# A change to a kernel

A Trainium2 kernel in Tile for eight cores. Each change is traced through the code before it is run; then its result is given, and at the end why.

## The inputs

From the reference program:

~~~python
kernel_name = 'mk_adj_ffn_d1_adj_r2_7227b1'
~~~

The reference program's inputs, by name, type and shape, before any split over the cores:

~~~text
x: bfloat16 [1354, 256]
adj: bfloat16 [1354, 1354]
L0_gnn_Wq: bfloat16 [256, 256]
L0_gnn_bq: bfloat16 [256]
L0_gnn_Wk: bfloat16 [256, 256]
L0_gnn_bk: bfloat16 [256]
L0_gnn_Wv: bfloat16 [256, 256]
L0_gnn_bv: bfloat16 [256]
L0_ffn_router_w: bfloat16 [256, 8]
L0_ffn_router_b: bfloat16 [8]
L0_ffn_w1: bfloat16 [8, 256, 512]
L0_ffn_b1: bfloat16 [8, 512]
L0_ffn_wg: bfloat16 [8, 512, 512]
L0_ffn_bg: bfloat16 [8, 512]
L0_ffn_wv: bfloat16 [8, 512, 512]
L0_ffn_bv: bfloat16 [8, 512]
L0_ffn_w2: bfloat16 [8, 512, 256]
L0_ffn_b2: bfloat16 [8, 256]
~~~

## The kernel

This version passes the check below.

~~~python
import concourse.bass as bass
from concourse import mybir
BF = mybir.dt.bfloat16
F16 = mybir.dt.float16
F32 = mybir.dt.float32
U32 = mybir.dt.uint32
ALU = mybir.AluOpType
ACT = mybir.ActivationFunctionType
AX = mybir.AxisListType
N = 1354
D = 256
H = 512
E = 8
QP = 85
NQ = 2 * QP
CH = [(0, 510), (510, 510), (1020, 334)]
KG = ((0, 6), (6, 12), (12, 16))
ALL8 = ("core_a", "core_b", "hbm")
FP = 1024 + 16
NWARM = 7
ROWS = (29, 30, 31)
ORDER = """
os:0/V mm/T0 os:1/V oa:0/V ol:0/A wx:0/T1 wx:1/T2 oa:1/V ol:1/A oe:0/A on:0/V by/T3 oe:1/A on:1/V bx/T4 qx:0/T5 we:1/A
qx:1/T6 qe:0/A be/A bf/V fb:0/T7 we:0/V bk/T2 me/A qe:1/V sx/P sh/P bg/A fm:0:1:0/T3 fm:0:1:1/T tm:1/T1 fo:0:1/V
fm:0:0:0/T5 fm:0:0:1/T fx:0/V te:1/V tm:0/T4 te:0/A fo:0:0/V fm:1:1:0/T6 S:0:2/T0 mx:0:2/V S:0:0/T2 mx:0:0/V sd:0/P
S:0:1/T3 S:1:0/T7 mx:0:1/V nm:0/V S:1:2/T1 ex:0:0/A mx:1:0/V mx:1:2/V S:1:1/T4 mx:1:1/V xb:0/P ex:0:1/A fm:1:1:1/T rw/P
pt:0:0/T5 ex:0:2/A wt/T0 po:0:0/V nm:1/V ex:1:0/A ex:1:1/A pt:0:1/T2 po:0:1/V za:0/V pt:0:2/T3 po:0:2/V pv:0:0/T7
pv:0:1/T pv:0:2/T wo/V ex:1:2/A pt:1:0/T1 ov:0/V po:1:0/V pt:1:1/T4 zb:0/V za:1/V pt:1:2/T5 po:1:1/A pr:0/T2 ad:0/V
po:1:2/A zb:1/V bs:0/V ba:0/V fo:1:1/A pv:1:0/T3 pv:1:1/T xb:1/P ra:0/A rb:0/A pv:1:2/T fb:1/T0 ov:1/V pr:1/T7 sl/A
fm:1:0:0/T1 fx:1/V n2:0/V ad:1/V t2:0/T4 tb:0/A bs:1/V ba:1/V fm:1:0:1/T fo:1:0/V gv:0:0/T5 gv:3:0/T2 ra:1/P tf:0/A
si:0:0/A si:3:0/A gv:7:0/T6 si:7:0/A rb:1/P n2:1/V gv:4:0/T3 am:7:0/V gv:1:0/T0 si:4:0/A si:1:0/A rm:0/T7 rc:0/V
gv:5:0/T4 am:3:0/V si:5:0/A am:4:0/V t2:1/T1 tb:1/A tf:1/A gv:6:0/T6 am:0:0/V gv:2:0/T7 am:5:0/V gv:2:1/T2 si:6:0/A
rt:0/V gv:3:1/T3 si:2:1/A si:3:1/A rm:1/T5 si:2:0/A am:1:0/V am:6:0/V am:2:1/V rc:1/V am:3:1/V gv:12:2/T1 si:12:2/A
gv:6:1/T4 si:6:1/A rt:1/V am:2:0/V gv:4:1/T0 ra_/V rh/A am:12:2/V gv:10:2/T6 gv:13:2/T2 si:10:2/A si:4:1/A rb_/V
gv:7:1/T5 am:6:1/V gv:15:2/T3 gv:8:2/T7 gv:0:1/T1 rc_/V am:10:2/V rd_/V sd:1/P si:7:1/A gv:11:2/T4 am:7:1/V gv:14:2/T6
re_/V si:13:2/A am:13:2/V w2/P rf_/V si:0:1/A si:8:2/A am:4:1/V gv:9:2/T5 si:15:2/A si:14:2/A rm_/P rg_/V gm:0:0/T2
go:0:0/A am:0:1/V am:8:2/V ga:7:0/P gt:0/T0 gu:0/V gm:1:0/T1 go:1:0/A am:14:2/V ga:6:0/V gm:1:1/T7 go:1:1/A gm:0:1/T0
gv:5:1/T2 gv:1:1/T6 gb:0/T1 y2:6:0/T go:0:1/A y2:7:0/T si:5:1/A ga:1:0/V y2:1:0/T si:1:1/A si:11:2/A am:15:2/V si:9:2/A
ga:15:2/V gt:1/T7 gu:1/V ga:4:1/V gv:17:2/T3 ga:3:0/P gv:19:2/T0 si:19:2/A gv:21:2/T7 am:5:1/V si:17:2/A am:1:1/V
gv:23:2/T2 si:23:2/A ga:2:1/P ga:0:0/V am:9:2/V am:11:2/V ga:12:2/P y2:12:0/T am:17:2/V y2:0:0/T am:23:2/V ga:13:2/P
ga:9:2/P gv:30:2/T6 ga:10:2/V si:30:2/A am:19:2/V gv:27:2/T5 am:30:2/V ga:11:2/P y2:15:0/T gb:1/T4 ga:14:2/P y2:9:0/T
gv:29:2/T3 y2:12:1/T gv:31:2/T2 gv:20:2/T0 y2:11:0/T ga:8:2/P y2:4:1/T y2:8:1/T y2:14:0/T si:27:2/A si:29:2/A gv:28:2/T6
ga:4:0/V y2:8:0/T am:27:2/V si:31:2/A ga:17:2/V ga:27:2/V y2:27:0/T gv:22:2/T5 am:29:2/V si:21:2/A am:21:2/V ga:23:2/P
y2:10:1/T ga:19:2/V y2:17:1/T si:28:2/A ga:5:1/P ga:6:1/P y2:13:0/T ga:30:2/P am:31:2/V am:28:2/V ga:1:1/V ga:21:2/V
ga:28:2/V gv:25:2/T3 ga:31:2/P si:20:2/A ga:2:0/P am:20:2/V gv:24:2/T7 si:22:2/A am:22:2/V si:24:2/A am:24:2/V y2:10:0/T
y2:3:0/T gv:16:2/T2 y2:30:0/T y2:23:0/T y2:19:1/T ga:0:1/V gv:26:2/T6 y2:13:1/T y2:21:0/T ga:22:2/V y2:15:1/T y2:31:0/T
y2:23:1/T si:25:2/A am:25:2/V y2:28:0/T si:16:2/A si:26:2/A ga:29:2/P y2:29:0/T am:26:2/V y2:1:1/T gv:18:2/T0 y2:4:0/T
ga:24:2/V ga:3:1/P y2:3:1/T ga:5:0/P y2:17:0/T y2:5:0/T y2:28:1/T y2:24:0/T ga:26:2/V y2:9:1/T y2:22:0/T ga:7:1/P
y2:19:0/T am:16:2/V y2:22:1/T y2:6:1/T ga:20:2/P si:18:2/A am:18:2/V y2:21:1/T ga:25:2/P y2:2:0/T y2:26:0/T ga:16:2/V
ga:18:2/V y2:25:0/T y2:20:0/T y2:20:1/T y2:16:0/T y2:18:0/T y2:25:1/T y2:7:1/T y2:24:1/T y2:5:1/T y2:16:1/T fa:0/A
y2:27:1/T y2:0:1/T y2:14:1/T fp:0/T5 y2:18:1/T y2:26:1/T y2:11:1/T y2:2:1/T fa:1/A fc:0/V y2:29:1/T7 y2:30:1/T y2:31:1/T
fp:1/T fc:1/V ft:0/P ft:1/P
"""
def input_shard_spec():
    s = {}
    for k in ("w1", "wg", "wv"):
        s["L0_ffn_" + k] = (ALL8, None, None)
    for k in ("b1", "bg", "bv"):
        s["L0_ffn_" + k] = (ALL8, None)
    return s
def kernel(tc, ins, outs):
    nc = tc.nc
    groups = [list(range(8))]
    with tc.sbuf_pool(name="sb", bufs=1) as sb, tc.psum_pool(name="ps", bufs=1) as pp:
        fall = [sb.tile([128, 8, FP], BF, name=f"fall{h}") for h in range(2)]
        finr = [sb.tile([QP, 8, D], BF, name=f"finr{q}") for q in range(2)]
        xTa = sb.tile([128, 8, 2 * NQ], F16, name="xTa")
        xha = sb.tile([QP, 8, 2 * D], F16, name="xha")
        with tc.collective(replica_groups=groups, shared_outs=[fall[0][:], fall[1][:], finr[0][:], finr[1][:], xTa[:], xha[:]], sems=6) as cc:
            with tc.manual_schedule():
                body(nc, tc, cc, sb, pp, fall, finr, xTa, xha, ins, outs)
def body(nc, tc, cc, sb, pp, fall, finr, xTa, xha, ins, outs):
    bank = []
    def psum(shape, dt, name):
        return pp.tile(shape, dt, name=name, tag=f"b{bank.pop(0)}", bufs=1)
    x = ins["x"]
    xo = sb.tile([QP, 2, D], BF, name="xo")
    wq = sb.tile([128, 2, D], BF, name="wq")
    wk = sb.tile([128, 2, D], BF, name="wk")
    wv_a = sb.tile([128, 2, D], BF, name="wva")
    adj = sb.tile([QP, 2, N], BF, name="adj")
    w1 = sb.tile([128, 2, H], BF, name="w1")
    wg = [sb.tile([128, 4, D], BF, name=f"wg{h}") for h in range(2)]
    wv = [sb.tile([128, 4, D], BF, name=f"wv{h}") for h in range(2)]
    w2 = sb.tile([128, 2, E, 2, D], BF, name="w2")
    rw = sb.tile([128, 2, E], BF, name="rw")
    rb = sb.tile([QP, E], BF, name="rb")
    b2 = sb.tile([128, D], BF, name="b2")
    bvb = sb.tile([QP, D], BF, name="bvb")
    warm = sb.tile([128, 512], BF, name="warm")
    brow = sb.tile([12, 128], BF, name="brow")
    bqr = sb.tile([2, 128], BF, name="bqr")
    bqT = sb.tile([128, 2], BF, name="bqT")
    id32 = sb.tile([128, 128], F32, name="id32")
    id16 = sb.tile([128, 128], F16, name="id16")
    idb = sb.tile([128, 128], BF, name="idb")
    SA = sb.tile([QP, 2, N], F32, name="SA")
    eps = sb.tile([128, 1], F32, name="eps")
    nhalf = sb.tile([128, 1], F32, name="nhalf")
    mvo = sb.tile([QP, 2, 2], F32, name="mvo")
    rso = sb.tile([QP, 2], F32, name="rso")
    xqh = sb.tile([QP, 2, D], F16, name="xqh")
    xqT = sb.tile([128, 2, NQ], F16, name="xqT")
    m16 = sb.tile([128, 2, D], F16, name="m16")
    bT = sb.tile([128, 12], BF, name="bT")
    bqk = sb.tile([128, 2], F32, name="bqk")
    tT = sb.tile([128, 2, NQ], F16, name="tT")
    st = sb.tile([QP, 4, 6], F32, name="st")
    w1T = sb.tile([128, 4, D], BF, name="w1T")
    fsend = [sb.tile([128, FP], BF, name=f"fsend{h}") for h in range(2)]
    wvT = sb.tile([128, 2, D], F16, name="wvT")
    xbv = sb.tile([QP, 2, D], F32, name="xbv")
    rwf = sb.tile([128, 2, E], F32, name="rwf")
    rbf = sb.tile([QP, E], F32, name="rbf")
    mx = sb.tile([QP, 2, 3], F32, name="mx")
    nmx = sb.tile([QP, 2], F32, name="nmx")
    zc = sb.tile([QP, 2, 3], F32, name="zc")
    rz = sb.tile([QP, 2], F32, name="rz")
    P = [sb.tile([QP, N], F16, name=f"P{qi}") for qi in range(2)]
    PT = [sb.tile([QP, 16, QP], F16, name=f"PT{qi}") for qi in range(2)]
    OT = [sb.tile([128, 2, QP], F16, name=f"OT{qi}") for qi in range(2)]
    x1 = sb.tile([QP, 2, D], F32, name="x1")
    x2 = sb.tile([QP, 2, D], F32, name="x2")
    x2Tb = sb.tile([128, 2, NQ], BF, name="x2Tb")
    x2Tf = sb.tile([128, 2, NQ], F32, name="x2Tf")
    mv2 = sb.tile([QP, 2, 2], F32, name="mv2")
    rs2 = sb.tile([QP, 2], F32, name="rs2")
    g16 = sb.tile([QP, 2, 128], BF, name="g16")
    gT = sb.tile([128, NQ], BF, name="gT")
    gbc = sb.tile([128, E, NQ], BF, name="gbc")
    a0 = sb.tile([128, 32, NQ], BF, name="a0")
    a1 = sb.tile([128, 32, NQ], BF, name="a1")
    def own_rows(eng):
        pid = eng.partition_id()
        return eng.snap(nc.s_assert_within(pid * NQ - ((pid + 1) // 8) * (8 * NQ - N), 0, N - NQ))
    nc.scalar.dma_start(out=xo[:], in_=x[bass.ds(own_rows(nc.scalar), NQ), :].rearrange("(q p) d -> p q d", q=2))
    for j, k in enumerate(("b1", "bg", "bv")):
        nc.scalar.dma_start(out=brow[4 * j:4 + 4 * j, :], in_=ins["L0_ffn_" + k].rearrange("a (k p) -> (a k) p", p=128))
    nc.scalar.preload_act_table_set("natural_log_exp_and_others")
    nc.sync.dma_start(out=wq[:], in_=ins["L0_gnn_Wq"].rearrange("(k p) d -> p k d", p=128))
    nc.sync.dma_start(out=wk[:], in_=ins["L0_gnn_Wk"].rearrange("(k p) d -> p k d", p=128))
    nc.sync.dma_start(out=w1[:], in_=ins["L0_ffn_w1"][0].rearrange("(k p) f -> p k f", p=128))
    adj_rows = own_rows(nc.sync)
    wsrc = {k: ins["L0_ffn_" + k][0].rearrange("(k p) (h f) -> h p k f", p=128, h=2) for k in ("wg", "wv")}
    nc.sync.dma_start(out=wg[0][:], in_=wsrc["wg"][0])
    nc.sync.dma_start(out=wv[0][:], in_=wsrc["wv"][0])
    nc.sync.dma_start(out=adj[:], in_=ins["adj"][bass.ds(adj_rows, NQ), :].rearrange("(q p) d -> p q d", q=2))
    nc.sync.dma_start(out=wg[1][:], in_=wsrc["wg"][1])
    w2v = ins["L0_ffn_w2"].rearrange("e (h k p) d -> h p e k d", p=128, k=2)
    nc.vector.memset(warm[:], 0.0)
    nc.vector.memset(g16[:], 0.0)
    nc.vector.memset(b2[:], 0.0)
    bank.append("7")
    ps_warm = psum([128, 512], F32, "ps_warm")
    for _ in range(NWARM):
        nc.tensor.matmul(ps_warm[:], lhsT=warm[:, :128], rhs=warm[:], start=True, stop=True)
    nc.gpsimd.memset(id32[:], 0.0)
    nc.gpsimd.affine_select(out=id32[:], in_=id32[:], compare_op=ALU.not_equal, fill=1.0, base=0, pattern=[[-1, 128]], channel_multiplier=1)
    nc.gpsimd.tensor_copy(idb[:], id32[:])
    nc.gpsimd.tensor_copy(id16[:], id32[:])
    nc.gpsimd.dma_start(out=bqr[:], in_=ins["L0_gnn_bq"].rearrange("(k p) -> k p", p=128))
    for h in range(2):
        nc.gpsimd.memset(fsend[h][:, 1024 + 8:], 0.0)
    nc.vector.memset(eps[:], 1e-5)
    nc.vector.memset(nhalf[:], -0.5)
    engs = {"T": nc.tensor, "V": nc.vector, "A": nc.scalar, "P": nc.gpsimd}
    def copy(eng, dst, src):
        if eng is nc.scalar:
            nc.scalar.copy(dst, src)
        else:
            eng.tensor_copy(dst, src)
    ps = {}
    lap = 8 * NQ - N
    def os(eng, q):
        nc.vector.bn_stats(out=st[:, q, :], in_=xo[:, q, :])
    def oa(eng, q):
        nc.vector.bn_aggr(out=mvo[:, q, :], in_=st[:, q, :])
    def ol(eng, q):
        nc.scalar.activation(rso[:, q:q + 1], mvo[:, q, 1:2], ACT.Ln, bias=eps[:QP, :])
    def oe(eng, q):
        nc.scalar.activation(rso[:, q:q + 1], rso[:, q:q + 1], ACT.Exp, scale=-0.5)
    def on(eng, q):
        nc.vector.tensor_scalar(out=xqh[:, q, :], in0=xo[:, q, :], scalar1=mvo[:, q, 0:1], scalar2=rso[:, q:q + 1], op0=ALU.subtract, op1=ALU.mult)
    def qx(eng, q):
        ps["q", q] = psum([128, 2, QP + 1], F16, f"ps_q{q}")
        for k in range(2):
            nc.tensor.transpose(ps["q", q][:, k, :QP], xqh[:, q, k * 128:(k + 1) * 128], id16[:QP, :QP])
    def qe(eng, q):
        copy(eng, xqT[:, :, q * QP:(q + 1) * QP], ps["q", q][:, :, :QP])
    def gather(out, mine, sem):
        inc = cc.remote_dma_broadcast_einops(out, mine, remote_sem=cc.sems[sem], repeat="R p f -> S p R f")
        cc.wait_inc(cc.sems[sem], inc, acquire=[out])
    def sx(eng):
        gather(xTa[:], xqT[:].rearrange("p k t -> p (k t)"), 4)
    def sh(eng):
        gather(xha[:], xqh[:].rearrange("p q d -> p (q d)"), 5)
        nc.gpsimd.memset(wv[1][:, 0, 0:1], 0.0)
        nc.sync.dma_start(out=wv[1][:], in_=wsrc["wv"][1])
        nc.sync.dma_start(out=wv_a[:], in_=ins["L0_gnn_Wv"].rearrange("(k p) d -> p k d", p=128))
        nc.sync.dma_start(out=bvb[:], in_=ins["L0_gnn_bv"][:].unsqueeze(0).to_broadcast([QP, D]))
        nc.sync.dma_start(out=rw[:], in_=ins["L0_ffn_router_w"].rearrange("(k p) e -> p k e", p=128))
        nc.sync.dma_start(out=rb[:], in_=ins["L0_ffn_router_b"][:].unsqueeze(0).to_broadcast([QP, E]))
        nc.sync.dma_start(out=b2[:E, :], in_=ins["L0_ffn_b2"][:, :])
    def mm(eng):
        ps["m"] = psum([128, 2, D], F32, "ps_m")
        for dh in range(2):
            for ok in range(2):
                nc.tensor.matmul(ps["m"][:, dh, :], lhsT=wq[:, ok, dh * 128:(dh + 1) * 128], rhs=wk[:, ok, :], start=(ok == 0), stop=(ok == 1))
    def me(eng):
        if eng is nc.scalar:
            nc.scalar.activation(m16[:], ps["m"][:], ACT.Copy, scale=1.0 / 32.0)
        else:
            nc.vector.tensor_scalar(out=m16[:], in0=ps["m"][:], scalar1=1.0 / 32.0, scalar2=None, op0=ALU.mult)
    def wx(eng, j):
        ps["w1", j] = psum([128, 2, D], BF, f"ps_w1{j}")
        for hk in range(2):
            for dk in range(2):
                nc.tensor.transpose(ps["w1", j][:, hk, dk * 128:(dk + 1) * 128], w1[:, dk, (2 * j + hk) * 128:(2 * j + hk + 1) * 128], idb[:])
    def we(eng, j):
        copy(eng, w1T[:, 2 * j:2 * j + 2, :], ps["w1", j][:])
    def bx(eng):
        ps["bq"] = psum([128, 2], BF, "ps_bqT")
        nc.tensor.transpose(ps["bq"][:], bqr[:], idb[:2, :2])
    def be(eng):
        copy(eng, bqT[:], ps["bq"][:])
    def by(eng):
        ps["b"] = psum([128, 12], BF, "ps_b")
        nc.tensor.transpose(ps["b"][:], brow[:], idb[:12, :12])
    def bf(eng):
        copy(eng, bT[:], ps["b"][:])
    def bk(eng):
        ps["bk"] = psum([128, 2], F32, "ps_bk")
        for dh in range(2):
            for ok in range(2):
                nc.tensor.matmul(ps["bk"][:, dh:dh + 1], lhsT=wk[:, ok, dh * 128:(dh + 1) * 128], rhs=bqT[:, ok:ok + 1], start=(ok == 0), stop=(ok == 1))
    def bg(eng):
        nc.scalar.activation(bqk[:], ps["bk"][:], ACT.Copy, scale=1.0 / 32.0)
    def tm(eng, dh):
        ps["t", dh] = psum([128, NQ], F32, f"ps_t{dh}")
        for dk in range(2):
            nc.tensor.matmul(ps["t", dh][:], lhsT=m16[:, dk, dh * 128:(dh + 1) * 128], rhs=xqT[:, dk, :], start=(dk == 0), stop=(dk == 1))
    def te(eng, dh):
        if eng is nc.scalar:
            nc.scalar.activation(tT[:, dh, :], ps["t", dh][:], ACT.Identity, bias=bqk[:, dh:dh + 1])
        else:
            nc.vector.tensor_scalar(out=tT[:, dh, :], in0=ps["t", dh][:], scalar1=bqk[:, dh:dh + 1], scalar2=None, op0=ALU.add)
    def fb(eng, h):
        ps["bf", h] = psum([128, 4], F32, f"ps_bf{h}")
        for j, w in enumerate((wg, wv)):
            for f2 in range(2):
                col = 2 * j + f2
                for hk in range(4):
                    nc.tensor.matmul(ps["bf", h][:, col:col + 1], lhsT=w[h][:, hk, f2 * 128:(f2 + 1) * 128], rhs=bT[:, hk:1 + hk], start=(hk == 0), stop=(hk == 3))
    def fx(eng, h):
        bo = fsend[h][:, 1024:].bitcast(F32)
        for j in range(2):
            nc.vector.tensor_tensor(out=bo[:, 2 * j:2 * j + 2], in0=ps["bf", h][:, 2 * j:2 * j + 2], in1=bT[:, 4 + 4 * j + 2 * h:6 + 4 * j + 2 * h], op=ALU.add)
    def fm(eng, h, dk, j):
        if j == 0:
            ps["f", h, dk] = psum([128, 2, D], F32, f"ps_f{h}{dk}")
        for hk in range(4):
            nc.tensor.matmul(ps["f", h, dk][:, j, :], lhsT=w1T[:, hk, dk * 128:(dk + 1) * 128], rhs=(wg, wv)[j][h][:, hk, :], start=(hk == 0), stop=(hk == 3))
    def fo(eng, h, dk):
        copy(eng, fsend[h][:, dk * 512:(dk + 1) * 512], ps["f", h, dk][:].rearrange("p j f -> p (j f)"))
    def w2_load(h):
        nc.gpsimd.memset(w2[:, h, 0, 0, 0:1], 0.0)
        for ft in range(2):
            nc.sync.dma_start(out=w2[:, h, :, ft, :], in_=w2v[h][:, :, ft, :])
    def sd(eng, h):
        inc = cc.remote_dma_broadcast_einops(fall[h][:].bitcast(U32), fsend[h][:].bitcast(U32), remote_sem=cc.sems[h], repeat="R p f -> S p R f")
        cc.wait_inc(cc.sems[h], inc, acquire=[fall[h][:]])
        if h == 0:
            w2_load(0)
    def w2_(eng):
        w2_load(1)
    def xb(eng, q):
        nc.gpsimd.tensor_tensor(out=xbv[:, q, :], in0=bvb[:], in1=xo[:, q, :], op=ALU.add)
    def rw_(eng):
        nc.gpsimd.tensor_copy(rwf[:], rw[:])
        nc.gpsimd.tensor_copy(rbf[:], rb[:])
    def S_(eng, q, c):
        c0, cw = CH[c]
        ps["S", q, c] = psum([QP, 512], F32, f"S{q}{c}")
        for c0, r0, r1, w in ((0, 0, 3, NQ),) if c == 0 else ((0, 3, 6, NQ),) if c == 1 else ((0, 6, 7, NQ - lap), (NQ - lap, 7, 8, NQ)):
            for k in range(2):
                out = ps["S", q, c][:, c0:c0 + (r1 - r0) * w].rearrange("p (r t) -> p r t", t=w)
                nc.tensor.matmul(out, lhsT=tT[:, k, q * QP:(q + 1) * QP], rhs=xTa[:, r0:r1, k * NQ:k * NQ + w], start=(k == 0), stop=(k == 1))
    def mx_(eng, q, c):
        c0, cw = CH[c]
        nc.vector.tensor_tensor_reduce(out=SA[:, q, c0:c0 + cw], in0=ps["S", q, c][:, :cw], in1=adj[:, q, c0:c0 + cw], scale=2.0, scalar=-3.0e38, op0=ALU.add, op1=ALU.max, accum_out=mx[:, q, c:c + 1])
    def nm(eng, q):
        nc.vector.tensor_reduce(out=nmx[:, q:q + 1], in_=mx[:, q, :], axis=AX.X, op=ALU.max, negate=True)
    def ex(eng, q, c):
        c0, cw = CH[c]
        nc.scalar.activation(P[q][:, c0:c0 + cw], SA[:, q, c0:c0 + cw], ACT.Exp, bias=nmx[:, q:q + 1], accum_out=zc[:, q, c:c + 1])
    def key_tile(i):
        r, j = divmod(i, 2)
        return r, j, (NQ * r if r < 7 else N - NQ) + QP * j, QP - lap if i == 13 else QP
    def pt(eng, q, g):
        i0, i1 = KG[g]
        ps["p", q, g] = psum([QP, 6, QP + 1], F16, f"ps_p{q}{g}")
        for i in range(i0, i1):
            k0 = key_tile(i)[2]
            nc.tensor.transpose(ps["p", q, g][:, i - i0, :QP], P[q][:, k0:k0 + QP], id16[:QP, :QP])
    def po(eng, q, g):
        i0, i1 = KG[g]
        copy(eng, PT[q][:, i0:i1, :], ps["p", q, g][:, :i1 - i0, :QP])
    def pv(eng, q, g):
        if g == 0:
            ps["o", q] = psum([128, 2, QP], F32, f"ps_o{q}")
        for i in range(*KG[g]):
            r, j, _, kp = key_tile(i)
            for dh in range(2):
                d0 = j * D + dh * 128
                nc.tensor.matmul(ps["o", q][:, dh, :], lhsT=xha[:kp, r, d0:d0 + 128], rhs=PT[q][:kp, i, :], start=(i == 0 and dh == 0), stop=(i == 15 and dh == 1))
    def ov(eng, q):
        copy(eng, OT[q][:], ps["o", q][:])
    def za(eng, q):
        nc.vector.reduce_sum(out=rz[:, q:q + 1], in_=zc[:, q, :], axis=AX.X)
    def zb(eng, q):
        nc.vector.reciprocal(rz[:, q:q + 1], rz[:, q:q + 1])
    def wt(eng):
        ps["wv"] = psum([128, 2, D], BF, "ps_wv")
        for ok in range(2):
            for dh in range(2):
                nc.tensor.transpose(ps["wv"][:, dh, ok * 128:(ok + 1) * 128], wv_a[:, ok, dh * 128:(dh + 1) * 128], idb[:])
    def wo(eng):
        copy(eng, wvT[:], ps["wv"][:])
    def pr(eng, q):
        ps["a", q] = psum([QP, D], F32, f"ps_a{q}")
        for dh in range(2):
            nc.tensor.matmul(ps["a", q][:], lhsT=OT[q][:, dh, :], rhs=wvT[:, dh, :], start=(dh == 0), stop=(dh == 1))
    def ad(eng, q):
        nc.vector.scalar_tensor_tensor(out=x1[:, q, :], in0=ps["a", q][:], scalar=rz[:, q:q + 1], in1=xbv[:, q, :], op0=ALU.mult, op1=ALU.add)
    def bs(eng, q):
        nc.vector.bn_stats(out=st[:, 2 + q, :], in_=x1[:, q, :])
    def ba(eng, q):
        nc.vector.bn_aggr(out=mv2[:, q, :], in_=st[:, 2 + q, :])
    def ra(eng, q):
        if eng is nc.scalar:
            nc.scalar.activation(rs2[:, q:q + 1], mv2[:, q, 1:2], ACT.Ln, bias=eps[:QP, :])
        else:
            nc.gpsimd.tensor_tensor(out=rs2[:, q:q + 1], in0=mv2[:, q, 1:2], in1=eps[:QP, :], op=ALU.add)
    def rb_(eng, q):
        if eng is nc.scalar:
            nc.scalar.activation(rs2[:, q:q + 1], rs2[:, q:q + 1], ACT.Exp, scale=-0.5)
        else:
            nc.gpsimd.tensor_tensor(out=rs2[:, q:q + 1], in0=rs2[:, q:q + 1], in1=nhalf[:QP, :], op=ALU.pow)
    def sl(eng):
        nc.scalar.preload_act_table(ACT.Silu)
    def n2(eng, q):
        nc.vector.tensor_scalar(out=x2[:, q, :], in0=x1[:, q, :], scalar1=mv2[:, q, 0:1], scalar2=rs2[:, q:q + 1], op0=ALU.subtract, op1=ALU.mult)
    def t2(eng, q):
        ps["2", q] = psum([128, 2, QP], F32, f"ps_2{q}")
        for k in range(2):
            nc.tensor.transpose(ps["2", q][:, k, :], x2[:, q, k * 128:(k + 1) * 128], id32[:QP, :QP])
    def tb(eng, q):
        copy(eng, x2Tb[:, :, q * QP:(q + 1) * QP], ps["2", q][:])
    def tf(eng, q):
        copy(eng, x2Tf[:, :, q * QP:(q + 1) * QP], ps["2", q][:])
    m8 = sb.tile([QP, 2, 8], F32, name="m8")
    uu = sb.tile([QP, 2, E], F32, name="uu")
    dd = sb.tile([QP, 2, E], F32, name="dd")
    ee = sb.tile([QP, 2, E], F32, name="ee")
    zz = sb.tile([QP, 2], F32, name="zz")
    ge = sb.tile([QP, 2, E], F32, name="ge")
    lg = sb.tile([QP, 2, E], F32, name="lg")
    def rm(eng, q):
        ps["r", q] = psum([QP, E], F32, f"ps_r{q}")
        for k in range(2):
            nc.tensor.matmul(ps["r", q][:], lhsT=x2Tf[:, k, q * QP:(q + 1) * QP], rhs=rwf[:, k, :], start=(k == 0), stop=(k == 1))
    def rc(eng, q):
        nc.vector.tensor_tensor(out=lg[:, q, :], in0=ps["r", q][:], in1=rbf[:], op=ALU.add)
    def rt(eng, q):
        nc.vector.max(out=m8[:, q, :], in_=lg[:, q, :])
    def per_row(ap):
        return ap.to_broadcast([QP, 2, E])
    def ra_(eng):
        nc.vector.tensor_tensor(out=dd[:], in0=lg[:], in1=per_row(m8[:, :, 0:1]), op=ALU.subtract)
        nc.vector.tensor_tensor(out=ge[:], in0=lg[:], in1=per_row(m8[:, :, 1:2]), op=ALU.is_ge)
    def rh(eng):
        nc.scalar.activation(uu[:], dd[:], ACT.Tanh, scale=0.5)
    def rb__(eng):
        nc.vector.tensor_scalar(out=dd[:], in0=uu[:], scalar1=-1.0, scalar2=1.0, op0=ALU.mult, op1=ALU.add)
    def rc_(eng):
        nc.vector.reciprocal(dd[:], dd[:])
    def rd_(eng):
        nc.vector.scalar_tensor_tensor(out=ee[:], in0=uu[:], scalar=1.0, in1=dd[:], op0=ALU.add, op1=ALU.mult)
    def re_(eng):
        nc.vector.reduce_sum(out=zz[:], in_=ee[:], axis=AX.X)
    def rm_(eng):
        nc.gpsimd.tensor_tensor(out=ge[:], in0=ge[:], in1=ee[:], op=ALU.mult)
    def rf_(eng):
        nc.vector.reciprocal(zz[:], zz[:])
    def rg_(eng):
        nc.vector.tensor_tensor(out=g16[:, :, :E], in0=ge[:], in1=per_row(zz[:].unsqueeze(2)), op=ALU.mult)
    def gm(eng, q, e4):
        ps["g", q, e4] = psum([128, 4, QP], F32, f"ps_gb{q}{e4}")
        for j in range(4):
            e = 4 * e4 + j
            nc.tensor.matmul(ps["g", q, e4][:, j, :], lhsT=g16[:, q, e:e + 1].to_broadcast([QP, 128]), rhs=idb[:QP, :QP], start=True, stop=True)
    def go(eng, q, e4):
        copy(eng, gbc[:, 4 * e4:4 * e4 + 4, q * QP:(q + 1) * QP], ps["g", q, e4][:])
    def gt(eng, q):
        ps["gt", q] = psum([128, QP + 1], BF, f"ps_g{q}")
        nc.tensor.transpose(ps["gt", q][:, :QP], g16[:, q, :], idb[:QP, :QP])
    def gu(eng, q):
        nc.vector.tensor_copy(gT[:, q * QP:(q + 1) * QP], ps["gt", q][:, :QP])
    steps = ORDER.split()
    left = [0, 0]
    for step in steps:
        if step.startswith(("gb:", "y2:")):
            name, *idx = step.split("/")[0].split(":")
            q = int(idx[-1])
            if name == "gb" or q == 0 or int(idx[0]) not in ROWS:
                left[q] += 2
    left_rows = len(ROWS) + 2
    opened = [False, False]
    yacc = [None, None]
    def split(s):
        return s // 16, (s % 16) // 2, s % 2
    def cols(t):
        return ((0, QP), (QP, NQ), (0, NQ))[t]
    def accumulate(q, dt, **kw):
        left[q] -= 1
        nc.tensor.matmul(yacc[q][:, dt, :], start=not opened[q], stop=left[q] == 0, **kw)
        opened[q] = True
    def gb(eng, q):
        yacc[q] = psum([128, 2, QP], F32, f"yacc{q}")
        for dt in range(2):
            accumulate(q, dt, lhsT=b2[:, dt * 128:(dt + 1) * 128], rhs=gT[:, q * QP:(q + 1) * QP])
    sgs = {}
    def gv(eng, s, t):
        h, e, f2 = split(s)
        c0, c1 = cols(t)
        ps["gv", s, t] = psum([128, 2, c1 - c0], F32, "gv")
        for j in range(2):
            for k in range(2):
                w0 = k * 512 + j * 256 + f2 * 128
                nc.tensor.matmul(ps["gv", s, t][:, j, :], lhsT=fall[h][:, e, w0:w0 + 128], rhs=x2Tb[:, k, c0:c1], start=(k == 0), stop=(k == 1))
    def si(eng, s, t):
        h, e, f2 = split(s)
        c0, c1 = cols(t)
        sgs[s, t] = sb.tile([128, NQ], BF, name="sg", tag="sg", bufs=8)
        nc.scalar.activation(sgs[s, t][:, :c1 - c0], ps["gv", s, t][:, 0, :], ACT.Silu, bias=fall[h][:, e, 1024:].bitcast(F32)[:, f2:f2 + 1])
    def am(eng, s, t):
        h, e, f2 = split(s)
        c0, c1 = cols(t)
        nc.vector.scalar_tensor_tensor(out=a0[:, s, c0:c1], in0=ps["gv", s, t][:, 1, :], scalar=fall[h][:, e, 1024:].bitcast(F32)[:, 2 + f2:3 + f2], in1=sgs[s, t][:, :c1 - c0], op0=ALU.add, op1=ALU.mult)
    def ga(eng, s, t):
        c0, c1 = cols(t)
        eng.tensor_tensor(out=a1[:, s, c0:c1], in0=a0[:, s, c0:c1], in1=gbc[:, split(s)[1], c0:c1], op=ALU.mult)
    def add_rows(d0, d1, **kw):
        nonlocal left_rows
        first = ("y", 1) not in ps
        if first:
            ps["y", 1] = psum([QP, D], F32, "ps_y1")
        left_rows -= 1
        nc.tensor.matmul(ps["y", 1][:, d0:d1], start=first, stop=left_rows == 0, **kw)
    def y2(eng, s, t):
        h, e, f2 = split(s)
        c0, c1 = cols(t)
        if t == 1 and s in ROWS:
            add_rows(0, D, lhsT=a1[:, s, c0:c1], rhs=w2[:, h, e, f2, :])
            return
        for dt in range(2):
            accumulate(t, dt, lhsT=w2[:, h, e, f2, dt * 128:(dt + 1) * 128], rhs=a1[:, s, c0:c1])
    yT = sb.tile([128, 2, NQ], BF, name="yT")
    fin = sb.tile([QP, 2, D], BF, name="fin")
    def fa(eng, q):
        copy(eng, yT[:, :, q * QP:(q + 1) * QP], yacc[q][:])
    def fp(eng, q):
        if q == 0:
            ps["y", 0] = psum([QP, D], F32, "ps_y0")
        for dt in range(2):
            kw = dict(lhsT=yT[:, dt, q * QP:(q + 1) * QP], rhs=idb[:])
            if q == 0:
                nc.tensor.matmul(ps["y", 0][:, dt * 128:(dt + 1) * 128], start=dt == 0, stop=dt == 1, **kw)
            else:
                add_rows(dt * 128, (dt + 1) * 128, **kw)
    def fc(eng, q):
        nc.vector.tensor_tensor(out=fin[:, q, :], in0=ps["y", q][:], in1=x1[:, q, :], op=ALU.add)
    def ft(eng, q):
        inc = cc.remote_dma_broadcast_einops(finr[q][:], fin[:, q, :], remote_sem=cc.sems[2 + q], repeat="R p f -> S p R f")
        cc.wait_inc(cc.sems[2 + q], inc, acquire=[finr[q][:]])
        ov = outs[0][0:NQ * 7, :].rearrange("(r q p) d -> q p r d", r=7, q=2)
        nc.sync.dma_start(out=ov[q], in_=finr[q][:, 0:7, :])
        if q == 0:
            nc.sync.dma_start(out=outs[0][NQ * 7:N - QP, :], in_=finr[0][lap:, 7, :])
        else:
            nc.scalar.dma_start(out=outs[0][N - QP:N, :], in_=finr[1][:, 7, :])
    table = dict(os=os, oa=oa, ol=ol, oe=oe, on=on, sx=sx, sh=sh)
    table.update(mm=mm, me=me, wx=wx, we=we, bx=bx, be=be, by=by, bf=bf, bk=bk, bg=bg, qx=qx, qe=qe, tm=tm, te=te)
    table.update(fb=fb, fx=fx, fm=fm, fo=fo, sd=sd, w2=w2_, xb=xb, rw=rw_, S=S_, mx=mx_, nm=nm, ex=ex, pt=pt, po=po, pv=pv, ov=ov)
    table.update(za=za, zb=zb, wt=wt, wo=wo, pr=pr, ad=ad, bs=bs, ba=ba, ra=ra, rb=rb_, sl=sl, n2=n2, t2=t2, tb=tb, tf=tf)
    table.update(rm=rm, rc=rc, rt=rt, ra_=ra_, rh=rh, rb_=rb__, rc_=rc_, rd_=rd_, re_=re_, rm_=rm_, rf_=rf_, rg_=rg_)
    table.update(gm=gm, go=go, gt=gt, gu=gu, gb=gb, gv=gv, si=si, am=am, ga=ga, y2=y2, fa=fa, fp=fp, fc=fc, ft=ft)
    for step in steps:
        name, e = step.split("/")
        bank[:] = e[1:]
        name, *idx = name.split(":")
        table[name](engs[e[0]], *map(int, idx))
~~~

## The check

Each version is built for the chip and then run in the instruction-level simulator with its race detector on. The run must end, and the outputs must be finite and agree with the reference within bounds. A version can fail by a data race, a semaphore race, a deadlock, NaN or inf, wrong values, a read of memory that it has not written, or a refusal by the build. The simulator fills memory that was never written with NaN and refuses most reads of bytes that still belong to an earlier tile. Tile gives a tile its slot at its first write; tiles of one tag take their slots in the order in which the code first writes them, while other ready work may be reordered; a deadlock over slots is found when the kernel is built. The race detector takes semaphore waits and drains, with what follows from them, as order. Queue order serves between TensorE's matmuls and transposes, except in the row-tile case below; on another engine it does not order a compute instruction's write after an earlier compute instruction's read, whatever the distance. It also counts as data races, when nothing orders them, two engines on one PSUM bank and 32-partition quadrant, reads included; two matmuls from different row tiles of one tiling mode into one bank and quadrant; and two Pool instructions in which different Q7 cores both read or both write the same 16 partitions, the cores being counted from each operand's start partition. A wait on an engine's compute instruction covers its earlier compute instructions. Most reads of SBUF or PSUM bytes last written under another tensor's name are refused, padding included.

## Change 1, to the kernel above

~~~diff
--- before.py
+++ after.py
@@ -337,15 +337,9 @@
     def ba(eng, q):
         nc.vector.bn_aggr(out=mv2[:, q, :], in_=st[:, 2 + q, :])
     def ra(eng, q):
-        if eng is nc.scalar:
-            nc.scalar.activation(rs2[:, q:q + 1], mv2[:, q, 1:2], ACT.Ln, bias=eps[:QP, :])
-        else:
-            nc.gpsimd.tensor_tensor(out=rs2[:, q:q + 1], in0=mv2[:, q, 1:2], in1=eps[:QP, :], op=ALU.add)
+        nc.gpsimd.tensor_scalar(out=rs2[:, q:q + 1], in0=mv2[:, q, 1:2], scalar1=1e-5, scalar2=-0.5, op0=ALU.add, op1=ALU.pow)
     def rb_(eng, q):
-        if eng is nc.scalar:
-            nc.scalar.activation(rs2[:, q:q + 1], rs2[:, q:q + 1], ACT.Exp, scale=-0.5)
-        else:
-            nc.gpsimd.tensor_tensor(out=rs2[:, q:q + 1], in0=rs2[:, q:q + 1], in1=nhalf[:QP, :], op=ALU.pow)
+        pass
     def sl(eng):
         nc.scalar.preload_act_table(ACT.Silu)
     def n2(eng, q):
~~~

### Trace

1. The diff, in order.
 - Hunk line 1: `ra` loses its engine branch. Both q now issue one `nc.gpsimd.tensor_scalar` writing `rs2[:, q:q + 1]` from `mv2[:, q, 1:2]`, with immediates 1e-5 and -0.5 and ops add, pow.
 - Hunk line 2: `rb_` becomes `pass`, so the in-place second pass over `rs2` goes, with its ScalarE Exp for q=0 and its Pool pow for q=1.
 - Tiles touched: `rs2` [85,2] F32, `mv2` [85,2,2] F32, and the reads of `eps` and `nhalf`. No PSUM bank, semaphore index or pool tag is named.

2. Dispatch. ORDER has `ra:0/A rb:0/A` and `ra:1/P ... rb:1/P`. The loop calls `table[name](engs[e[0]], *map(int, idx))`. The new `ra(eng, q)` ignores `eng`, so `ra:0/A` goes to Pool. `rb` maps to `rb_`, which takes (eng, q) and returns. The routing names `ra_` and `rb_` in the table map to other functions (`ra_`, `rb__`) and are untouched. Neither step has a bank digit, so `bank` is set empty and nothing pops it.

3. Values. Before, q=0 computed exp(-0.5·ln(var+1e-5)), with `eps` memset to 1e-5; q=1 computed (var+1e-5) pow -0.5. Now both compute (in0 + 1e-5) pow -0.5, with op0 applied first. Operand `mv2[:, q, 1:2]` is the variance slot, since `n2` uses `mv2[:, q, 0:1]` as the mean. Variance is non-negative, so the base is at least about 1e-5 and the result is finite, at most about 316. The result is written once, and no later `rb_` raises it again.

4. Legality. All operands are SBUF F32, and Pool touches no PSUM here. The shapes match: out [85,1], in [85,1], scalars immediate. Does Pool accept pow? The replaced line `nc.gpsimd.tensor_tensor(... op=ALU.pow)` shows that Pool carries this ALU op in tensor_tensor form. The Trainium skill does not say whether Pool's tensor_scalar takes pow as a second op. No printed rule refuses it, but a small doubt is left open.

5. First write before read. `mv2[:, q, :]` is written by `ba` on VectorE. ORDER has `ba:0/V` before `ra:0`, and `ba:1/V` before `ra:1`. `rs2[:, 0:1]` is written by `ra:0`, then read by `n2:0/V` as a pointer scalar. Column 1 is written by `ra:1/P` and read by `n2:1/V`. Each is a cross-engine producer and consumer on a tracked tile, and Tile emits those semaphores. The removed `rb_` waits guarded only accesses that have gone; `n2` now depends on `ra`'s write directly.

6. Could Pool's queue stall in a cycle? The Pool order around the change is `sd:0`, `xb:0`, `rw`, `xb:1`, `ra:0` (new), `ra:1`, `sd:1`, `w2`, `rm_`. `ra:0` needs `ba:0`, then `bs:0`, then `ad:0`. `ad:0` needs `xb:0` (earlier on Pool), `pr:0` and `zb:0`, none of which needs a later Pool instruction. VectorE then runs `fx:1`, `n2:0` (waits for `ra:0`), `ad:1` (needs `xb:1`, before `ra:0` on Pool). `ra:1` needs `ba:1`, after `ad:1`. The chain only goes forward: `ra:0`, `n2:0`, `ad:1`, `ba:1`, `ra:1`, `n2:1`.

7. Pool neighbours. `xb:1` writes `xbv`; `ra:0` reads `mv2` column 0 and writes `rs2` column 0; `ra:1` uses the other column. Is there a Q7 overlap? Every operand starts at partition 0 with 85 rows, so core k serves rows 16k onward in each instruction and no two cores share 16 partitions. The former read-after-write on `rs2` between two Pool instructions no longer exists.

8. ScalarE. `ra:0` and `rb:0` were its last Ln and Exp before `sl/A`. Now `fo:1:1/A` is followed by `sl`, which preloads Silu. The remaining `ol`, `oe` and `ex` all come before `sl`, under the preloaded log-and-exp set. No later ScalarE work read `rs2`.

9. Leftovers. `eps` is still read by `ol`. `nhalf` is memset by VectorE and now never read; an unread tile holds only 4 bytes per partition and no reader waits on it.

10. Weighing. The riskiest new access is `ra:0` on Pool between `ba:0` and `n2:0`; Tile's tracked dependencies on `mv2` and `rs2` close it, and step 6 finds no cycle. The values agree algebraically. The residual risk is a build refusal of add-then-pow in Pool's tensor_scalar, for which no printed rule speaks. A pass is forecast.

Verdict before the run: it passes the check (chance of passing: 88 in 100).

### Result

The version was refused by the build.

~~~text
AssertionError: tensor_scalar on nc.gpsimd: op0=add and op1=pow must each be one of bypass, add, subtract, mult, max, min, is_equal, is_gt, is_ge, is_le, is_lt, the Pool engine's TENSOR_SCALAR op set (neuron-cc: NCC_IXCG966 "Instruction engine check failed (Pool)"; a bit-vector op pair is a Vector-engine-only form there, NCC_IBIR766). not_equal and the bit-vector ops run on nc.vector.tensor_scalar; divide, pow, mod and abs_max on neither engine's tensor_scalar
~~~

## Trying a fix

The build refuses tensor_scalar on nc.gpsimd because op1=pow is outside the Pool engine's TENSOR_SCALAR op set; op0=add is inside it. The new line in `ra` asks for `op0=ALU.add, op1=ALU.pow`. Step 4 of the trace left this open as a doubt: the removed Pool pow was a `tensor_tensor`, and that form does not vouch for `tensor_scalar`. The message says that neither engine's tensor_scalar takes pow, so moving the line to VectorE would not cure it. A repair that keeps the change has to raise the sum to -0.5 by an accepted instruction while both q stay on Pool and `rb_` stays empty. The add keeps its immediate 1e-5, and the old `tensor_tensor` pow with `nhalf[:QP, :]` follows it inside `ra`. No other printed tensor_scalar uses pow.

~~~diff
--- before.py
+++ after.py
@@ -338,5 +338,6 @@
         nc.vector.bn_aggr(out=mv2[:, q, :], in_=st[:, 2 + q, :])
     def ra(eng, q):
-        nc.gpsimd.tensor_scalar(out=rs2[:, q:q + 1], in0=mv2[:, q, 1:2], scalar1=1e-5, scalar2=-0.5, op0=ALU.add, op1=ALU.pow)
+        nc.gpsimd.tensor_scalar(out=rs2[:, q:q + 1], in0=mv2[:, q, 1:2], scalar1=1e-5, scalar2=None, op0=ALU.add)
+        nc.gpsimd.tensor_tensor(out=rs2[:, q:q + 1], in0=rs2[:, q:q + 1], in1=nhalf[:QP, :], op=ALU.pow)
     def rb_(eng, q):
         pass
~~~

The only tensor_scalar op left in `ra` is add, which the message lists, and the pow line is the one that passed for q=1. The two Pool instructions meet in `rs2`, as the old pair did, and Tile orders them; all operands start at partition 0, so the Q7 cores keep their rows. Pool's order gains no cycle: `ad:0` needs only `xb:0`, which is earlier. A small risk remains in the single-op Pool form and in rounding for q=0. Chance of passing: 93 in 100.

The patched version passed the check.

The run confirms that the build takes the single-op Pool `tensor_scalar` and that q=0 passes with the Pool `pow`; the patched version was not run on a chip. The patch cures the fault and gives up only the one-instruction form. The forecast's "`ad:0` needs only `xb:0`" holds only for its direct inputs from Pool: `ad` also reads `ps["a", q]` from `pr:0` and `rz` from `zb:0`.

## Why change 1 failed

The rule that decides the case comes from the message: on Pool, each op of a `tensor_scalar` is checked against that instruction form's own list. Before the change these lines were protected by their form. For q=0 no Pool instruction was used, only Ln and Exp on ScalarE. For q=1 both Pool instructions were `tensor_tensor`, which the check had accepted.

On a chip. The build refuses this version, so no program exists and nothing reaches a chip.

The trace in hindsight. Step 4 asked the right question and had no answer to it: it took the `nc.gpsimd.tensor_tensor(... op=ALU.pow)` line as support, noted "No printed rule refuses it", and left "a small doubt" open. That leaned on an op carried over from one instruction form to another. Step 10 named the refusal as the residual risk but ranked it below a pass, and called `ra:0` on Pool between `ba:0` and `n2:0` the riskiest access. The patched version keeps that access, and it passes.

The printed code gave a hint, not proof: it kept a [128, 1] tile `nhalf`, memset to -0.5, only to feed `pow` as a tensor, while its `nc.vector.tensor_scalar` lines use only subtract, mult and add. The op list itself stands in the message alone.

Step 9's "4 bytes per partition" is the data size; a tile is padded, so the slot is larger, with no effect on the result. The routing, dependency and queue steps 2, 5 and 6 agree with the code.

To carry over. When a change puts work into a `tensor_scalar`, whatever instructions it replaces, check each op against the set that `tensor_scalar` takes on that engine. An op accepted in `tensor_tensor`, here `pow`, is no evidence for `tensor_scalar`.
